# A change to a kernel

A Trainium2 kernel in raw Bass. Each change is traced through the code before it is run; then its result is given, and at the end why.

## The inputs

From the reference program:

~~~python
kernel_name = 'mk_sandwich_d1_jaxref_r4_669de5'
~~~

The reference program's inputs, by name, type and shape:

~~~text
L0_attn_x: float32 [1, 4096, 256]
L0_attn_w_qkv: float32 [256, 768]
L0_attn_b_qkv: float32 [768]
L0_attn_w_proj: float32 [256, 256]
L0_attn_b_proj: float32 [256]
L0_ffn_q_proj_w: float32 [128, 256]
L0_ffn_router_w: float32 [48, 128]
L0_ffn_aux_keys: float32 [1024, 128]
L0_ffn_aux_values: float32 [1024, 256]
L0_ffn_reliability_mask: float32 [1024]
L0_ffn_unc_w1: float32 [64, 256]
L0_ffn_unc_b1: float32 [64]
L0_ffn_unc_w2: float32 [1, 64]
L0_ffn_unc_b2: float32 [1]
L0_ffn_gate_w1: float32 []
L0_ffn_gate_bias: float32 []
~~~

## The kernel

This version passes the check below. Parts that the changes do not touch are left out, as marked.

~~~python
from contextlib import ExitStack
import concourse.bass as bass
from concourse import mybir
F32 = mybir.dt.float32
BF16 = mybir.dt.bfloat16
F32R = mybir.dt.float32r
ALU = mybir.AluOpType
ACT = mybir.ActivationFunctionType
AX = mybir.AxisListType
P = 128
CH = 512
EPS = 1e-5
# ... lines 13 to 18 left out
def sandwich_kernel(nc, x, w_qkv, b_qkv, w_proj, b_proj, q_proj_w, router_w, aux_keys, aux_values,
                    reliability_mask, unc_w1, unc_b1, unc_w2, unc_b2, gate_w1, gate_bias, out):
    _, T, C = x.shape
    H = 16
    D = C // H
    NT = T // P
    NC = T // CH
    TPC = CH // P
    CC = C // P
    BOT = q_proj_w.shape[0]
    RD = router_w.shape[0]
    N = aux_keys.shape[0]
    NV = N // P
    F1 = unc_w1.shape[0]
    SCALE = float(D) ** -0.5
    RSQ = float(RD) ** -0.5
# ... lines 35 to 38 left out
    KG = NT
# ... lines 40 to 45 left out
    QH = CH // 2
    SRING = 3
    S_BANK = [4, 5, 6]
# ... lines 49 to 63 left out
    def s_bank(it, at):
        return S_BANK[(RING * it + at) % SRING]
    W3_LOADS = 14
    LOAD_EVERY = 4
    RUS = 64
    MASKROW = RD
    assert D == 16 and H % NB == 0 and C == 256 and T == 4096 and BOT == P and RD < RUS and N == 1024
    x_t = x[0].rearrange("(t p) c -> p t c", p=P)
    out_t = out[0].rearrange("(t p) c -> p t c", p=P)
    parts_dram = nc.dram_tensor("qk_parts", (2, 2, C, T), F32, kind="Internal").ap()
    with ExitStack() as ctx:
        def sb(name, shape, dt=F32):
            return ctx.enter_context(nc.sbuf_tensor(name, shape, dt))
        def sem(name):
            return ctx.enter_context(nc.semaphore(name))
        ps = ctx.enter_context(nc.psum_tensor("ps", [P, 8, CH], F32))
        x_sb = sb("x_sb", [P, NT, C])
        v_all = sb("v_all", [P, NT * C])
        attn = sb("attn", [P, NT * C])
        work = sb("work", [P, 6656])
        q_at = nc.sbuf_base
        q_stack = sb("q_stack", [P, NB, T], F32R)
        k_at = nc.sbuf_base
# ... lines 87 to 92 stand in the diff
        o_sb = sb("o_sb", [P, QH])
        ident = sb("ident", [P, P])
        ident_bf = sb("ident_bf", [P, P], BF16)
        comb_sb = sb("comb_sb", [P, 2, 4, D + 1])
        stats = sb("stats", [P, TPC, 6])
        mv = sb("mv", [P, TPC, 2])
        rstd = sb("rstd", [P, TPC])
        veps = sb("veps", [P, TPC])
        minus_half = sb("minus_half", [P, TPC])
        partial = sb("partial", [P, TPC, 4])
        negmax = sb("negmax", [P, TPC])
        nm_rest = sb("nm_rest", [P, 2, TPC])
# ... lines 105 to 110 stand in the diff
        qk_f32 = k_raw[:, 0:4 * CH].rearrange("p (g t) -> p g t", g=4)
        bv = work[:, 3584:4096].rearrange("p (a c) -> p a c", a=2)
        bqk = work[:, 4096:4100]
        xnT = attn[:, 0:NC * CC * CH].rearrange("p (c k t) -> p c k t", c=NC, k=CC)
        v_src = [work[:, 1024 * b:1024 * (b + 1)].rearrange("p (k t) -> p k t", k=CC) for b in range(2)]
# ... lines 116 to 122 stand in the diff
        picked_flat = [q_raw[:, 1024 * (b + 2):1024 * (b + 3)] for b in range(2)]
        wts_flat = [k_raw[:, 1024 * b:1024 * (b + 1)] for b in range(2)]
        picked = [v.rearrange("p (a n) -> p a n", a=2) for v in picked_flat]
        wts = [v.rearrange("p (a n) -> p a n", a=2) for v in wts_flat]
        values = k_raw[:, 4096:6144].rearrange("p (v c) -> p v c", v=NV)
        rkT = k_raw[:, 6144:7168]
# ... lines 129 to 137 left out
        ones = q_raw[:, 7232:7360]
        small = q_raw[:, 7360:7424]
        rbias, u2w, u2b, gw, gb = (small[:, i:i + 1] for i in range(5))
        lvs, lvm, lvr = (small[:, i:i + 1] for i in range(5, 8))
        nbias, wsum, wrec = (small[:, i:i + TPC] for i in range(8, 8 + 3 * TPC, TPC))
        lv, learned, gate, gtmp = (q_raw[:, i:i + NT] for i in range(7424, 7424 + 4 * NT, NT))
# ... lines 144 to 146 left out
        hvar = q_raw[:, 7664:7664 + NT]
# ... lines 148 to 150 left out
        def sc_banks(n):
            first = 0 if n == 0 else 4 if n % 2 else 6
            return ps[:, first:first + 2, :]
        PIECES = [(c, 0, TPC) for c in range(NC - 1)] + [(NC - 1, 0, 2), (NC - 1, 2, TPC)]
        GATES = [(0, NC // 2 + 1), (NC // 2 + 1, NC - 1), (NC - 1, NC)]
        attn_rows = attn[:, :].rearrange("p (t c) -> p t c", c=C)
# ... lines 157 to 197 left out
        dve_passed = sem("dve_passed")
        pool_passed = sem("pool_passed")
        pe_passed = sem("pe_passed")
        w3_in = sem("w3_in")
# ... lines 202 to 207 stand in the diff
        y_psum = sem("y_psum")
        y_own = sem("y_own")
        y_evac = sem("y_evac")
        var_ready = sem("var_ready")
        rs_ready = sem("rs_ready")
        h_ready = sem("h_ready")
        hT_psum = sem("hT_psum")
# ... lines 215 to 220 stand in the diff
        sc_psum = sem("sc_psum")
        top_ready = sem("top_ready")
        picked_ready = sem("picked_ready")
        e_ready = sem("e_ready")
        w_sum = sem("w_sum")
        wr_ready = sem("wr_ready")
        wT_psum = sem("wT_psum")
        wT_ready = sem("wT_ready")
        agg_psum = sem("agg_psum")
        agg_ready = sem("agg_ready")
        lv_ready = sem("lv_ready")
        lv_own = sem("lv_own")
        lvt_ready = sem("lvt_ready")
# ... lines 234 to 238 left out
        g_a = sem("g_a")
# ... lines 240 to 251 left out
        def _(sp):
            for c in range(NC):
                sp.dma_start(x_sb[:, TPC * c:TPC * (c + 1), :], x_t[:, TPC * c:TPC * (c + 1), :]).then_inc(x_in[min(c, 2)], 16)
            with sp.Fori(0, NC) as c:
                for g in range(4):
                    sp.wait_ge(split_done, c * 4 + (g + 1 + CREDIT[split_done]))
                    dst = parts_dram[g // 2, :, (g % 2) * P:(g % 2 + 1) * P, bass.ds(c * CH, CH)]
                    sp.dma_start(dst.rearrange("r f t -> f r t"), qk_part[:, g, :, :]).then_inc(parts_out[g], 16)
            def load_first(slots, done):
                for n in slots:
                    for stack, qk, part in ((k_stack, 1, SLOT_K[n]), (q_stack, 0, SLOT_Q[n])):
                        sp.dma_start(stack[SLOT_ROW[n]:SLOT_ROW[n] + D, 1, 0:T].bitcast(F32),
                                     parts_dram[qk, part, 0:D, :]).then_inc(done, 16)
            def load_stack(h, b, after):
                for n, (row, pq, pk) in enumerate(zip(SLOT_ROW, SLOT_Q, SLOT_K)):
                    for m, (stack, qk, part) in enumerate(((k_stack, 1, pk), (q_stack, 0, pq))):
                        sp.wait_ge(pv_done, after + (2 * n + m) * LOAD_EVERY)
                        sp.dma_start(stack[row:row + D, b, 0:T].bitcast(F32), parts_dram[qk, part, h * D:(h + 1) * D, :]
# ... lines 270 to 280 left out
            for dst, src in (
# ... lines 282 to 287 left out
                (u1w[0:F1, :], unc_w1),
                (rbias[RUS:RUS + F1, :], unc_b1.rearrange("(f a) -> f a", a=1)),
                (u2w[RUS:RUS + F1, :], unc_w2.rearrange("a f -> f a")),
                (u2b, unc_b2.partition_broadcast(P)),
                (gw, gate_w1.partition_broadcast(P)),
                (gb, gate_bias.partition_broadcast(P)),
                (rkT[MASKROW:MASKROW + 1, :], reliability_mask.rearrange("(a n) -> a n", a=1)),
# ... lines 295 to 297 left out
            for p, (c, lo, hi) in enumerate(PIECES):
# ... lines 299 to 302 left out
                sp.dma_start(out_t[:, TPC * c + lo:TPC * c + hi, :], res[c % 2][:, lo:hi, :]).then_inc(out_done[c % 2], 16)
            for b in range(2):
                sp.wait_ge(out_done[b], 16 * sum(c % 2 == b for c, _, _ in PIECES))
        @block.gpsimd
        def _(pool):
            pool.dma_start(wqkv, w_qkv.rearrange("(k p) n -> p k n", p=P)).then_inc(wqkv_in, 16)
            pool.dma_start(bqk, b_qkv[0:2 * C].rearrange("(g p) -> p g", p=P), allow_slow_non_contiguous=True).then_inc(w_in, 16)
            for a in range(2):
                pool.dma_start(bv[:, a, :], b_qkv[2 * C:3 * C].partition_broadcast(P)).then_inc(w_in, 16)
# ... lines 312 to 325 left out
            def powers(n, own, rs):
                pool.sem_inc(pool_passed, 1)
                pool.tensor_scalar(veps[:, 0:TPC], mv[:, 0:TPC, 1], EPS, None, ALU.add).then_inc(own, 1)
# ... lines 329 to 348 left out
            with pool.Fori(0, NC) as c:
                for j in range(2):
                    pool.wait_ge(v_evac, c * 2 + (j + 1 + CREDIT[v_evac]))
                    pair = v_rows[:, bass.ds(c * TPC + 2 * j, 2), :]
                    pool.tensor_tensor(pair, pair, bv, ALU.add).then_inc(v_biased, 1)
            pool.wait_ge(v_biased, 2 * NC)
            copy_v(0, 1)
            def split_max(mi):
# ... lines 357 to 361 left out
                pool.tensor_tensor(nm_rest[:, 0, :], negmax[:, :], nm_parts[:, :, 0], ALU.subtract).then_inc(pool_own, 1)
# ... lines 363 to 366 left out
                pool.tensor_tensor(nm_rest[:, 1, :], nm_rest[:, 0, :], nm_parts[:, :, 1], ALU.subtract).then_inc(pool_own, 1)
# ... lines 368 to 383 left out
            pool.memset(rkT, 0.0).then_inc(w3_init, 1)
            pool.memset(ones, 1.0).then_inc(w3_init, 1)
            pool.memset(wcat, 0.0).then_inc(w3_init, 1)
            pool.memset(rbias, 0.0).then_inc(w3_init, 1)
            pool.wait_ge(w3_init, 4)
            pool.affine_select(out=rbias, in_=rbias, compare_op=ALU.not_equal, fill=float(RD) ** 0.5, base=-MASKROW,
# ... lines 390 to 396 left out
            def normed_variance(c):
                pool.wait_ge(rs_ready, c * 2 + 2)
                pool.tensor_tensor(veps[:, :], rstd[:, :], rstd[:, :], ALU.mult).then_inc(hv_own, 1)
                pool.wait_ge(hv_own, c + 1)
                pool.tensor_tensor(hvar[:, TPC * c:TPC * (c + 1)], veps[:, :], mv[:, :, 1], ALU.mult).then_inc(hv_done, 1)
# ... lines 402 to 404 left out
            def result_powers(p):
                c, lo, hi = PIECES[p]
# ... lines 407 to 409 left out
                pool.tensor_scalar(veps[:, lo:hi], o_mv[:, b, lo:hi, 1], EPS, None, ALU.add).then_inc(o_pow, 1)
                pool.wait_ge(o_pow, p * 2 + 1)
                pool.tensor_tensor(o_rstd[:, b, lo:hi], veps[:, lo:hi], minus_half[:, lo:hi], ALU.pow).then_inc(o_pow, 1)
                pool.wait_ge(o_pow, p * 2 + 2)
                pool.tensor_tensor(o_shift[:, b, lo:hi], o_nmean[:, b, lo:hi], o_rstd[:, b, lo:hi],
                                   ALU.mult).then_inc(o_rs, 1)
            def add_result(p):
                c, lo, hi = PIECES[p]
# ... lines 418 to 421 left out
                pool.tensor_tensor(res[c % 2][:, lo:hi, :], o2[c % 4][:, lo:hi, :], x_sb[:, TPC * c + lo:TPC * c + hi, :],
                                   ALU.add).then_inc(res_ready, 1)
            result_powers(0)
            for p in range(1, len(PIECES)):
# ... lines 426 to 428 left out
        def _(act):
            act.wait_ge(primed, 1)
            act.activation(lead[:, :], ident[:, 0:1], ACT.Copy)
            def move_xnT(c):
                act.wait_ge(t_ready, c + 1)
                act.activation(xnT[:, bass.ds(c, 1), :, :].rearrange("p a k t -> p (a k) t"), ps[:, 0:2, :],
                               ACT.Copy).then_inc(xnT_ready, 1)
            def evacuate_qk(c, g):
# ... lines 437 to 439 left out
                act.activation(qk_f32[:, g, :], ps[:, 2 + g, :], ACT.Identity,
                               bias=bqk[:, g:g + 1]).then_inc(f_ready, 1)
                act.activation(qk_part[:, g, 0, :].bitcast(F32R), ps[:, 2 + g, :], ACT.Identity,
                               bias=bqk[:, g:g + 1]).then_inc(f_ready, 1)
# ... lines 444 to 452 left out
            def copy_xnT(c, b):
                act.wait_ge(v_ready, c * 2 + (CREDIT[v_ready] - 2))
                act.activation(v_src[b], xnT[:, bass.ds(c, 1), :, :].rearrange("p a k t -> p (a k) t"),
                               ACT.Copy).then_inc(vsrc_ready, 1)
            def evacuate_v(c):
                for j in range(2):
                    act.wait_ge(v_ready, c * 2 + (j + 1 + CREDIT[v_ready]))
                    act.activation(v_rows[:, bass.ds(c * TPC + 2 * j, 2), :],
                                   ps[:, 4 + j, :].rearrange("p (a c) -> p a c", a=2), ACT.Copy).then_inc(v_evac, 1)
# ... lines 462 to 469 left out
            def move_max_row(b, c, n, m):
                act.wait_ge(mrow_ready, n + 1 + CREDIT[mrow_ready])
                bank = s_bank(n // 2 - 1, row_at[m]) if n >= 2 else S_BANK[(m - 2) % SRING]
                act.activation(q_stack[MROW:MROW + MROWS, b, bass.ds(c * CH, CH)], ps[0:MROWS, bank, :],
                               ACT.Copy).then_inc(mrow_done, 1)
            def exponential(g, a, it):
# ... lines 476 to 478 left out
                bank = s_bank(it, score_at[2 * g + a])
                act.activation(probs[:, g % DEPTH, a, :], ps[:, bank, :], ACT.Exp, scale=SCALE).then_inc(exp_done, 1)
            def move_comb(it, bank):
                act.wait_ge(comb_ready, it + 1)
                act.wait_ge(comb_used, it + CREDIT[comb_used])
                act.activation(comb_sb[:, :, :, :], ps[:, bank, 0:2 * P].rearrange("p (i a e) -> p i a e", i=2, a=4)[:, :, :, 0:D + 1],
                               ACT.Copy).then_inc(comb_in, 1)
            def move_aT(c):
                act.wait_ge(aT_psum, c + 1)
                act.activation(aT[:, :, :], ps[:, 0:2, :], ACT.Copy).then_inc(aT_ready, 1)
            def move_hT(c):
                act.wait_ge(hT_psum, c + 1)
# ... lines 491 to 497 stand in the diff
                act.activation(o_sb[:, :], ps[:, O_BANK, 0:QH], ACT.Copy).then_inc(o_evac, 1)
            def attend(it, next_row, moves={}):
                for g in range(LAG, KG):
# ... lines 501 to 523 left out
            attend(ITS - 1, None, {8: lambda: move_aT(0), 12: lambda: move_aT(1), 16: lambda: move_aT(2),
                                   20: lambda: move_aT(3), 24: lambda: move_aT(4), 26: lambda: move_hT(0),
                                   28: lambda: move_ru(0)})
# ... lines 527 to 534 stand in the diff
                    act.wait_ge(wT_psum, n - 1)
                act.activation(wts[n % 2], sc_banks(n), ACT.Exp,
                               bias=nbias[:, n % TPC:n % TPC + 1], scale=RSQ).then_inc(e_ready, 1)
            def move_wT(n):
                act.wait_ge(wT_psum, n + 1)
# ... lines 540 to 545 stand in the diff
            def gate_exp(batch, of, after, n):
                lo, hi = (TPC * c for c in GATES[batch])
                act.wait_ge(after, n)
                act.activation(gtmp[:, lo:hi], of[:, lo:hi], ACT.Exp, scale=-1.0).then_inc(g_e, 1)
            def normalise(p):
                c, lo, hi = PIECES[p]
                act.wait_ge(o_rs, p + 1)
                for i in range(lo, hi):
# ... lines 554 to 559 stand in the diff
            exponentials(1)
# ... lines 561 to 571 stand in the diff
                    move_aT(c + 5)
                gelu(c + 1)
# ... lines 574 to 608 stand in the diff
            def tile_stats(src, n, own, mv_tiles=mv, lo=0, hi=TPC):
                dve.sem_inc(dve_passed, 1)
                for i in range(lo, hi):
# ... lines 612 to 615 left out
                for i in range(lo, hi):
# ... lines 617 to 622 left out
            def norm_chunk(c):
                dve.wait_ge(rstd_done, c + 1)
                for i in range(TPC):
                    dve.tensor_scalar(xn[:, i, :], x_tile(c, i), mv[:, i, 0:1], rstd[:, i:i + 1],
                                      ALU.subtract, ALU.mult).then_inc(xn_ready, 1)
            def split(c, g):
                dve.wait_ge(f_ready, c * 8 + (2 * (g + 1) + CREDIT[f_ready]))
                dve.tensor_tensor(qk_part[:, g, 1, :].bitcast(F32R), qk_f32[:, g, :], qk_part[:, g, 0, :],
                                  ALU.subtract).then_inc(split_done, 1)
# ... lines 632 to 652 left out
            def combine_used(it, pair, h):
# ... lines 654 to 656 left out
                dve.tensor_tensor(attn_pairs[:, pair, h, :, :, :], comb_sb[:, :, :, 0:D],
                                  rinv[:, :, :].unsqueeze(3).to_broadcast([P, 2, 4, D]), ALU.mult).then_inc(comb_used, 1)
# ... lines 659 to 673 left out
                                          negate=True).then_inc(negmax_ready, 1)
            def h_tile(c, i):
                return v_rows[:, c * TPC + i, :]
# ... lines 677 to 683 stand in the diff
                                  bproj, ALU.add).then_inc(y_evac, 1)
            def projected_stats(c):
                dve.wait_ge(y_evac, 2 * c + 2)
# ... lines 687 to 689 left out
            def add_block(c):
                dve.wait_ge(rs_ready, 2 * c + 1)
                for i in range(TPC):
                    last = dve.tensor_scalar(h_tile(c, i), h_tile(c, i), mv[:, i, 0:1], rstd[:, i:i + 1],
                                             ALU.subtract, ALU.mult)
# ... lines 695 to 697 left out
                dve.tensor_tensor(xc, xc, v_rows[:, TPC * c:TPC * (c + 1), :], ALU.add).then_inc(y_own, 1)
# ... lines 699 to 701 left out
            def norm_block(c):
                dve.wait_ge(rs_ready, 2 * c + 2)
                for i in range(TPC):
                    last = dve.tensor_scalar(h_tile(c, i), block_x(c, i), mv[:, i, 0:1], rstd[:, i:i + 1],
                                             ALU.subtract, ALU.mult)
                last.then_inc(h_ready, 1)
            def take_top(n):
                i = n % TPC
                sc = sc_banks(n)
                dve.wait_ge(sc_psum, n + 1)
                dve.sem_inc(dve_passed, 1)
                dve.max(top8[:, i, :], sc).then_inc(top_ready, 1)
                dve.wait_ge(top_ready, n + 1)
                dve.tensor_scalar(nbias[:, i:i + 1], top8[:, i, 0:1], -RSQ, None, ALU.mult)
# ... lines 716 to 721 stand in the diff
                                         op0=ALU.is_equal, op1=ALU.mult,
# ... lines 723 to 736 stand in the diff
                dve.tensor_scalar(lvm, ps[:, 3, 0:1], 1.0 / T, 1e-6, ALU.mult, ALU.add).then_inc(lvt_used, 1)
                dve.wait_ge(lvt_used, 1)
                dve.reciprocal(lvr, lvm).then_inc(g_own, 1)
                dve.wait_ge(g_own, 1)
                dve.tensor_scalar(lv, lv, lvr, 0.5, ALU.mult, ALU.mult).then_inc(g_own, 1)
            def gate_argument(batch):
                lo, hi = (TPC * c for c in GATES[batch])
                own = 2 + 6 * batch
                dve.wait_ge(g_own, own)
                dve.wait_ge(g_e, 2 * batch + 1)
                dve.tensor_scalar(gtmp[:, lo:hi], gtmp[:, lo:hi], 1.0, None, ALU.add).then_inc(g_own, 1)
                dve.wait_ge(g_own, own + 1)
                dve.reciprocal(gate[:, lo:hi], gtmp[:, lo:hi]).then_inc(g_own, 1)
                dve.wait_ge(g_own, own + 2)
                dve.scalar_tensor_tensor(out=lv[:, lo:hi], in0=gate[:, lo:hi], scalar=2.5, in1=lv[:, lo:hi],
                                         op0=ALU.mult, op1=ALU.add).then_inc(g_own, 1)
                dve.wait_ge(g_own, own + 3)
                dve.tensor_scalar(lv[:, lo:hi], lv[:, lo:hi], 0.0, 5.0, ALU.max, ALU.min).then_inc(g_own, 1)
                dve.wait_ge(g_own, own + 4)
                dve.tensor_scalar(gate[:, lo:hi], lv[:, lo:hi], gw, gb, ALU.mult, ALU.add).then_inc(g_a, 1)
            def gate_value(batch):
                lo, hi = (TPC * c for c in GATES[batch])
                own = 6 + 6 * batch
                dve.wait_ge(g_e, 2 * batch + 2)
                dve.tensor_scalar(gtmp[:, lo:hi], gtmp[:, lo:hi], 1.0, None, ALU.add).then_inc(g_own, 1)
# ... lines 762 to 768 stand in the diff
                    dve.wait_ge(res_ready, c - 3)
                dve.wait_ge(agg_ready, TPC * c + hi)
                for i in range(lo, hi):
                    n = c * TPC + i
# ... lines 773 to 778 stand in the diff
                dve.tensor_scalar(o_nmean[:, b, lo:hi], o_mv[:, b, lo:hi, 0], -1.0, None, ALU.mult).then_inc(o_var, 1)
            for c in range(AHEAD):
                row_max(c, range(16), None)
# ... lines 782 to 786 left out
            dve.tensor_copy(keysT.rearrange("p (a n) -> p a n", a=2), ps[:, 0:2, :]).then_inc(w3_e, 1)
            dve.tensor_copy(routT, ps[:, 2, 0:RD]).then_inc(w3_e, 1)
            dve.tensor_copy(wcat[:, :, RUS:RUS + F1], ps[:, 2, P:P + CC * F1].rearrange("p (k n) -> p k n", k=CC)
# ... lines 790 to 795 stand in the diff
            projected(0, 0)
            projected(0, 1)
            projected_stats(0)
            add_block(0)
            block_stats(0)
            projected(1, 0)
            norm_block(0)
            projected(1, 1)
            projected_stats(1)
            add_block(1)
            projected(2, 0)
            block_stats(1)
            projected(2, 1)
            norm_block(1)
            projected_stats(2)
            add_block(2)
            projected(3, 0)
            block_stats(2)
            projected(3, 1)
            norm_block(2)
# ... lines 816 to 842 stand in the diff
                take_top(n + 4)
                tile_turn(n + 3)
                block_stats(ahead)
                keep_learned(c + 1)
                take_top(n + 5)
            n = 4 * TPC
            tile_turn(n)
            norm_block(NC - 1)
# ... lines 851 to 908 stand in the diff
            dve.tensor_tensor(res[c % 2][:, lo:hi, :], o2[c % 4][:, lo:hi, :], x_sb[:, TPC * c + lo:TPC * c + hi, :],
                              ALU.add).then_inc(last_ready, 1)
        @block.tensor
        def _(pe):
# ... lines 913 to 927 left out
            def project_v(c, b, j):
                pe.wait_ge(vsrc_ready, c + 1)
                pe.wait_ge(v_evac, c * 2 + (j + 1))
                for a in range(2):
                    i = 2 * j + a
                    for k in range(CC):
                        last = pe.matmul(ps[:, 4 + j, C * a:C * (a + 1)], v_src[b][:, k, P * i:P * (i + 1)],
                                         wqkv[:, k, 2 * C:3 * C], start=(k == 0), stop=(k == CC - 1))
# ... lines 936 to 953 left out
            def max_half(k, e, mi, b1, c, slot):
                if e == 0:
                    pe.wait_ge(max_used, mi * 16 + k + 1)
                last = pe.matmul(ps[:, 2 * slot + e, :],
                                 q_stack[HALF:HALF + ROWS, b1, c * CH + (k // 4) * P:c * CH + (k // 4 + 1) * P],
                                 k_stack[HALF:HALF + ROWS, b1, CH * (2 * (k % 4) + e):CH * (2 * (k % 4) + e + 1)],
# ... lines 960 to 962 left out
            def bank_free(it, at, rows=True):
                what, n = ring[at - SRING]
                if what == "row" and not rows:
                    what, n = ring[at - 2 * SRING]
                if what == "score":
                    pe.wait_ge(exp_done, it * (2 * KG) + (n + 1 - (2 * KG if at < SRING else 0) + CREDIT[exp_done]))
# ... lines 969 to 972 left out
                return s_bank(it, at)
            def score(g, a, it, b, j, rows):
                if g == 0:
                    pe.wait_ge(mrow_done, it * 2 + (a + 1 + CREDIT[mrow_done]))
                bank = bank_free(it, score_at[2 * g + a], rows)
                at = j * (2 * CH) + a * CH
                pe.matmul(ps[:, bank, :], k_stack[0:HALF, b, P * g:P * (g + 1)],
                          q_stack[0:HALF, b, at:at + CH], start=True, stop=True).then_inc(s_ready, 1)
# ... lines 981 to 989 left out
            def combine(it, bank):
                pe.wait_ge(o_evac, it + 1)
                for i in range(2):
                    last = pe.transpose(ps[:, bank, P * i:P * (i + 1)], o_sb[:, P * i:P * (i + 1)], ident[:, :])
                last.then_inc(comb_ready, 1)
            def max_row(n, bank):
                pe.wait_ge(nmparts_ready, n + 1 + CREDIT[nmparts_ready])
                for i in range(TPC):
                    last = pe.matmul(ps[0:MROWS, bank, P * i:P * (i + 1)], nm_parts[:, i, :], ident_bf[:, :],
                                     start=True, stop=True)
                last.then_inc(mrow_ready, 1)
            def step(g, it, b, j, ahead, before):
                p = LEAD + g
                for a in range(2):
                    score(g, a, it, b, j, bool(ahead))
                    if p // 16 < len(ahead):
                        max_half(p % 16, a, it * 2 + (AHEAD + p // 16), *ahead[p // 16], p % 2)
                if before:
                    weighted_values(*before)
            def attend(it, b, j, ahead, following, extra={}):
                for g in range(LAG, KG):
                    step(g, it, b, j, ahead, (g - LAG, it, b) if g > LAG + 1 else None)
# ... lines 1012 to 1014 left out
                    if g == COMB_STEP:
                        combine(it, bank_free(it, comb_at, bool(ahead)))
# ... lines 1017 to 1062 left out
            def transpose_weights():
# ... lines 1064 to 1067 left out
                for k in range(CC):
                    pe.transpose(ps[:, 2, P + F1 * k:P + F1 * (k + 1)], u1w[0:F1, P * k:P * (k + 1)], ident[0:F1, 0:F1])
                pe.transpose(ps[:, 2, 0:RD], routw[0:RD, :], ident[0:RD, 0:RD]).then_inc(w3_t, 1)
            def route_weights():
                pe.wait_ge(w3_e, 3)
                for a in range(2):
                    pe.matmul(ps[0:RD, a, :], routT, keysT[:, CH * a:CH * (a + 1)], start=True, stop=True)
# ... lines 1075 to 1078 left out
            def attn_transpose(c, free, n):
                pe.wait_ge(free, n)
                pe.wait_ge(comb_used, ITS - PAIRS + 2 + c // 2 + CREDIT[comb_used])
                transpose_chunk(attn_rows[:, TPC * c:TPC * (c + 1), :], aT_psum)
            def project_out(c, j, bank, free, n):
                pe.wait_ge(aT_ready, c + 1)
                pe.wait_ge(free, n)
                for a in range(2):
                    i = 2 * j + a
                    for k in range(CC):
                        last = pe.matmul(ps[:, bank, C * a:C * (a + 1)], aT[:, k, P * i:P * (i + 1)], wproj[:, k, :],
                                         start=(k == 0), stop=(k == CC - 1))
                last.then_inc(y_psum, 1)
            def norm_transpose(c, free, n):
                pe.wait_ge(free, n)
                pe.wait_ge(h_ready, c + 1)
                transpose_chunk(v_rows[:, TPC * c:TPC * (c + 1), :], hT_psum)
            def route(c, free, n):
# ... lines 1097 to 1100 left out
                last.then_inc(r_psum, 1)
            def learn(c, bank, free, n):
                pe.wait_ge(free, n)
                pe.wait_ge(u_ready, c + 1)
                for i in range(TPC):
                    last = pe.matmul(ps[:, bank, i:i + 1], g1T[RUS:RUS + F1, P * i:P * (i + 1)], u2w[RUS:RUS + F1, :],
# ... lines 1107 to 1119 stand in the diff
                pe.wait_ge(w_sum, n + 1)
                for v in range(NV):
                    last = pe.transpose(ps[:, v // 4, P * (v % 4):P * (v % 4 + 1)], wts_flat[n % 2][:, P * v:P * (v + 1)],
                                        ident[:, :])
                last.then_inc(wT_psum, 1)
# ... lines 1125 to 1131 stand in the diff
                    last = pe.matmul(ps[:, 2, 0:C], wT[n % 2][:, v, :], values[:, v, :],
                                     start=(v == 0), stop=(v == NV - 1))
                last.then_inc(agg_psum, 1)
            attend_head(H - 1, 0, True)
            attend(ITS - 2, 0, PAIRS - 2, chunks_ahead(0, PAIRS - 2, True), (0, PAIRS - 1, []))
            attend(ITS - 1, 0, PAIRS - 1, [], None,
                   {2: transpose_weights, 5: route_weights,
                    7: lambda: attn_transpose(0, w3_e, 4),
                    9: lambda: project_out(0, 0, 2, w3_e, 5),
                    10: lambda: project_out(0, 1, 3, w3_e, 5),
                    11: lambda: attn_transpose(1, aT_ready, 1),
                    13: lambda: project_out(1, 0, 2, y_evac, 1),
                    14: lambda: project_out(1, 1, 3, y_evac, 2),
                    15: lambda: attn_transpose(2, aT_ready, 2),
                    17: lambda: project_out(2, 0, 2, y_evac, 3),
                    18: lambda: project_out(2, 1, 3, y_evac, 4),
                    19: lambda: attn_transpose(3, aT_ready, 3),
                    21: lambda: project_out(3, 0, 2, y_evac, 5),
                    22: lambda: project_out(3, 1, 3, y_evac, 6),
                    23: lambda: attn_transpose(4, aT_ready, 4),
                    25: lambda: norm_transpose(0, aT_ready, 5),
                    27: lambda: route(0, y_evac, 8),
# ... lines 1154 to 1190 stand in the diff
                if ahead + 1 < NC:
                    attn_transpose(ahead + 1, wT_ready, n + 2)
                aggregate(n)
                if ahead + 1 < NC:
                    transpose_picked(n + 2, aT_ready, ahead + 2)
                else:
# ... lines 1197 to 1203 stand in the diff
                    lookup_scores(n + 5)
                aggregate(n + 2)
            aggregate(NT - 1)
INPUTS = ["L0_attn_x", "L0_attn_w_qkv", "L0_attn_b_qkv", "L0_attn_w_proj", "L0_attn_b_proj", "L0_ffn_q_proj_w",
          "L0_ffn_router_w", "L0_ffn_aux_keys", "L0_ffn_aux_values", "L0_ffn_reliability_mask", "L0_ffn_unc_w1",
          "L0_ffn_unc_b1", "L0_ffn_unc_w2", "L0_ffn_unc_b2", "L0_ffn_gate_w1", "L0_ffn_gate_bias"]
def kernel(**inputs):
# ... lines 1211 to 1222 left out
    result = run_bass_kernel_spmd(nc, [arrays], core_ids=[0])
    return result.results[0]["out"]
~~~

## The check

Each version is built for the chip and then run in the instruction-level simulator with its race detector on. The run must end, and the outputs must be finite and agree with the reference within bounds. A version can fail by a data race, a semaphore race, a deadlock, NaN or inf, wrong values, a read of memory that it has not written, or a refusal by the build. The simulator fills memory that was never written with NaN and refuses most reads of bytes that still belong to an earlier tile. The race detector takes semaphore waits and drains, with what follows from them, as order. Queue order serves between TensorE's matmuls and transposes, except in the row-tile case below; on another engine it does not order a compute instruction's write after an earlier compute instruction's read, whatever the distance. It also counts as data races, when nothing orders them, two engines on one PSUM bank and 32-partition quadrant, reads included; two matmuls from different row tiles of one tiling mode into one bank and quadrant; and two Pool instructions in which different Q7 cores both read or both write the same 16 partitions, the cores being counted from each operand's start partition. A wait on an engine's compute instruction covers its earlier compute instructions. Most reads of SBUF or PSUM bytes last written under another tensor's name are refused, padding included.

## Change 1, to the kernel above

~~~diff
--- before.py
+++ after.py
@@ -87,6 +87,7 @@
         k_stack = sb("k_stack", [P, NB, T], F32R)
         q_raw = nc.alloc_sbuf_tensor_at("q_raw", [P, NB * T], F32, offset=q_at)
         k_raw = nc.alloc_sbuf_tensor_at("k_raw", [P, NB * T], F32, offset=k_at)
+        rk_parts = nc.alloc_sbuf_tensor_at("rk_parts", [P, 2, N], F32R, offset=q_at + 4 * T)
         qk_part = nc.alloc_sbuf_tensor_at("qk_part", [P, 4, 2, CH], F32, offset=q_at)
         v_head = sb("v_head", [P, NB, NT, 32])
         aT = sb("aT", [P, CC, CH])
@@ -105,6 +106,7 @@
         nm_parts = sb("nm_parts", [P, TPC, MROWS], BF16)
         rinv = sb("rinv", [P, 2, 4])
         lead = sb("lead", [P, 1])
+        ru = sb("ru", [P, CH], F32R)
         v_rows = v_all[:, :].rearrange("p (t c) -> p t c", c=C)
         xn = work[:, 0:1024].rearrange("p (t c) -> p t c", t=TPC)
         wqkv = work[:, 2048:3584].rearrange("p (k n) -> p k n", k=CC)
@@ -116,7 +118,6 @@
         probs = work[:, 0:DEPTH * 2 * CH].rearrange("p (r j t) -> p r j t", r=DEPTH, j=2)
         v_head_flat = v_head[:, :, :, :].rearrange("p b t d -> p (b t d)")
         hT = work[:, 5120:6144].rearrange("p (k t) -> p k t", k=CC)
-        ru = work[:, 6144:6656]
         g1T = k_raw[:, 2048:2560]
         o2 = [work[:, 1024 * b:1024 * (b + 1)].rearrange("p (t c) -> p t c", t=TPC) for b in range(4)]
         res = [v.rearrange("p (t c) -> p t c", t=TPC) for v in (k_raw[:, 2560:3584], v_head_flat[:, 0:1024])]
@@ -202,6 +203,7 @@
         w3_init = sem("w3_init")
         w3_t = sem("w3_t")
         w3_e = sem("w3_e")
+        rk_own = sem("rk_own")
         pow_own = sem("pow_own")
         aT_psum = sem("aT_psum")
         aT_ready = sem("aT_ready")
@@ -215,6 +217,7 @@
         hT_ready = sem("hT_ready")
         r_psum = sem("r_psum")
         r_ready = sem("r_ready")
+        low_ready = sem("low_ready")
         u_ready = sem("u_ready")
         l_psum = sem("l_psum")
         l_ready = sem("l_ready")
@@ -491,7 +494,7 @@
                 act.activation(hT, ps[:, 0:2, :], ACT.Copy).then_inc(hT_ready, 1)
             def move_ru(c):
                 act.wait_ge(r_psum, c + 1)
-                act.activation(ru, ps[:, 3, :], ACT.Identity, bias=rbias).then_inc(r_ready, 1)
+                act.activation(ru[0:RUS, :], ps[0:RUS, 3, :], ACT.Identity, bias=rbias[0:RUS, :]).then_inc(r_ready, 1)
             def move_o(it):
                 act.wait_ge(pv_done, it * KG + (KG + CREDIT[pv_done]))
                 act.wait_ge(comb_ready, it + 1)
@@ -527,8 +530,9 @@
             def gelu(c):
                 if c > 0:
                     act.wait_ge(l_psum, c)
-                act.wait_ge(r_ready, c + 1)
-                act.activation(g1T[RUS:RUS + F1, :], ru[RUS:RUS + F1, :], ACT.Gelu).then_inc(u_ready, 1)
+                act.wait_ge(r_psum, c + 1)
+                act.activation(g1T[RUS:RUS + F1, :], ps[RUS:RUS + F1, 3, :], ACT.Gelu, bias=rbias[RUS:RUS + F1, :]
+                               ).then_inc(u_ready, 1)
             def exponentials(n):
                 act.wait_ge(picked_ready, n + 1)
                 if n >= 2:
@@ -540,6 +544,11 @@
                 if n >= 2:
                     act.wait_ge(agg_psum, n - 1)
                 act.activation(wT2[n % 2], ps[:, 0:2, :], ACT.Copy).then_inc(wT_ready, 1)
+            def keep_agg(n):
+                act.wait_ge(agg_psum, n + 1)
+                act.wait_ge(wr_ready, n + 1)
+                act.activation(attn_rows[:, n, :], ps[:, 2, 0:C], ACT.Copy, scale=wrec[:, n % TPC:n % TPC + 1]
+                               ).then_inc(agg_ready, 1)
             def log_variance():
                 act.wait_ge(hv_done, NC)
                 act.activation(lv, hvar, ACT.Ln, bias=1.0).then_inc(lv_ready, 1)
@@ -554,6 +563,11 @@
                     last = act.activation(o2[c % 4][:, i, :], o2[c % 4][:, i, :], ACT.Identity,
                                           bias=o_shift[:, c % 4, i:i + 1], scale=o_rstd[:, c % 4, i:i + 1])
                 last.then_inc(z_ready, 1)
+            def tile_end(n):
+                if n >= 1:
+                    keep_agg(n - 1)
+                if n + 2 < NT:
+                    exponentials(n + 2)
             exponentials(0)
             move_comb(ITS, S_BANK[2])
             gelu(0)
@@ -561,11 +575,19 @@
             for c in range(NC - 1):
                 n = c * TPC
                 move_wT(n)
-                move_hT(c + 1)
+                if c < 4:
+                    move_hT(c + 1)
                 if c == 4:
                     log_variance()
                     gate_exp(0, learned, l_ready, GATES[0][1])
-                exponentials(n + 2)
+                if c == 5:
+                    gate_exp(1, learned, l_ready, GATES[1][1])
+                if c >= 4:
+                    keep_agg(n - 1)
+                    move_hT(c + 1)
+                    exponentials(n + 2)
+                else:
+                    tile_end(n)
                 move_wT(n + 1)
                 move_ru(c + 1)
                 if c + 5 < NC:
@@ -574,35 +596,36 @@
                 if c == 4:
                     gate_exp(0, gate, g_a, 1)
                 if c == 6:
-                    gate_exp(1, gate, g_a, 2)
-                exponentials(n + 3)
+                    normalise(2)
+                tile_end(n + 1)
                 move_wT(n + 2)
                 if c == 5:
                     normalise(0)
                 if c == 6:
                     normalise(3)
-                exponentials(n + 4)
+                    gate_exp(1, gate, g_a, 2)
+                tile_end(n + 2)
                 move_wT(n + 3)
                 if c == 5:
                     normalise(1)
-                    gate_exp(1, learned, l_ready, GATES[1][1])
                 if c == 6:
-                    normalise(4)
-                exponentials(n + 5)
-                if c == 5:
-                    normalise(2)
+                    gate_exp(2, learned, l_ready, GATES[2][1])
+                tile_end(n + 3)
             n = (NC - 1) * TPC
             move_wT(n)
+            tile_end(n)
+            move_wT(n + 1)
+            normalise(4)
+            tile_end(n + 1)
+            move_wT(n + 2)
+            gate_exp(2, gate, g_a, 3)
+            tile_end(n + 2)
+            move_wT(n + 3)
             normalise(5)
-            gate_exp(2, learned, l_ready, GATES[2][1])
-            exponentials(n + 2)
-            move_wT(n + 1)
-            gate_exp(2, gate, g_a, 3)
-            exponentials(n + 3)
-            move_wT(n + 2)
+            tile_end(n + 3)
             normalise(6)
-            move_wT(n + 3)
             normalise(7)
+            keep_agg(NT - 1)
             normalise(8)
         @block.vector
         def _(dve):
@@ -677,7 +700,7 @@
             def block_x(c, i):
                 return x_sb[:, c * TPC + i, :]
             def projected(c, j):
-                bank = 2 + j if c < 4 else 3
+                bank = 2 + j if c <= 4 else 3
                 dve.wait_ge(y_psum, 2 * c + j + 1)
                 at = c * TPC + 2 * j
                 dve.tensor_tensor(v_rows[:, at:at + 2, :], ps[:, bank, :].rearrange("p (a c) -> p a c", a=2),
@@ -716,6 +739,8 @@
                 dve.match_replace(picked[n % 2], top8[:, i, :], sc, TAKEN).then_inc(picked_ready, 1)
             def weigh(n):
                 i = n % TPC
+                if n >= TPC:
+                    dve.wait_ge(agg_ready, n - TPC + 1)
                 dve.wait_ge(e_ready, n + 1)
                 dve.wait_ge(picked_ready, n + 1)
                 dve.scalar_tensor_tensor(out=wts_flat[n % 2], in0=picked_flat[n % 2], scalar=TAKEN, in1=wts_flat[n % 2],
@@ -723,14 +748,13 @@
                                          accum_out=wsum[:, i:i + 1]).then_inc(w_sum, 1)
                 dve.wait_ge(w_sum, n + 1)
                 dve.reciprocal(wrec[:, i:i + 1], wsum[:, i:i + 1]).then_inc(wr_ready, 1)
-            def keep_agg(n):
-                dve.wait_ge(agg_psum, n + 1)
-                dve.wait_ge(wr_ready, n + 1)
-                dve.tensor_scalar(attn_rows[:, n, :], ps[:, 2, 0:C], wrec[:, n % TPC:n % TPC + 1], None,
-                                  ALU.mult).then_inc(agg_ready, 1)
+            def route_low(c):
+                dve.wait_ge(r_ready, c + 1)
+                dve.scalar_tensor_tensor(out=ru[RUS:P, :], in0=ps[0:RUS, 3, :], scalar=rbias[0:RUS, :],
+                                         in1=ru[0:RUS, :].bitcast(F32), op0=ALU.add, op1=ALU.subtract).then_inc(low_ready, 1)
             def keep_learned(c):
                 dve.wait_ge(l_psum, c + 1)
-                dve.tensor_scalar(learned[:, TPC * c:TPC * (c + 1)], ps[:, 2 if c == 0 else 3, 0:TPC], u2b, None,
+                dve.tensor_scalar(learned[:, TPC * c:TPC * (c + 1)], ps[:, 3, 0:TPC], u2b, None,
                                   ALU.add).then_inc(l_ready, 1)
             def mean_log():
                 dve.wait_ge(lvt_ready, 1)
@@ -762,7 +786,7 @@
                 dve.wait_ge(g_own, own + 1)
                 dve.reciprocal(gate[:, lo:hi], gtmp[:, lo:hi]).then_inc(g_own, 1)
                 dve.wait_ge(g_own, own + 2)
-            def result(p):
+            def result_sum(p):
                 c, lo, hi = PIECES[p]
                 b = c % 4
                 if c >= 4 and lo == 0:
@@ -773,6 +797,9 @@
                     last = dve.scalar_tensor_tensor(out=o2[b][:, i, :], in0=attn_rows[:, n, :], scalar=gate[:, n:n + 1],
                                                     in1=h_tile(c, i), op0=ALU.mult, op1=ALU.add)
                 last.then_inc(o_own, 1)
+            def result_stats(p):
+                c, lo, hi = PIECES[p]
+                b = c % 4
                 dve.wait_ge(o_own, 3 * p + 1)
                 tile_stats(lambda i: o2[b][:, i, :], 3 * p + 1, o_own, o_mv[:, b, :, :], lo, hi).then_inc(o_own, 1)
                 dve.wait_ge(o_own, 3 * p + 3)
@@ -790,6 +817,13 @@
                             ).then_inc(w3_e, 1)
             dve.wait_ge(w3_t, 2)
             dve.tensor_copy(rkT[0:RD, :].rearrange("p (a n) -> p a n", a=2), ps[0:RD, 0:2, :]).then_inc(w3_e, 1)
+            dve.wait_ge(w3_e, 4)
+            for at in (0, RUS):
+                dve.tensor_copy(rk_parts[at:at + RUS, 0, :], rkT[0:RUS, :]).then_inc(rk_own, 1)
+            dve.wait_ge(rk_own, 2)
+            for at in (0, RUS):
+                dve.tensor_tensor(rk_parts[at:at + RUS, 1, :], rkT[0:RUS, :], rk_parts[0:RUS, 0, :].bitcast(F32),
+                                  ALU.subtract).then_inc(rk_own, 1)
             dve.tensor_copy(wcat[:, :, 0:RD], ps[:, 2, 2 * P:3 * P].rearrange("p (k n) -> p k n", k=CC)[:, :, 0:RD]
                             ).then_inc(w3_e, 1)
             combine_used(ITS - 1, PAIRS - 2, H - 1)
@@ -816,27 +850,27 @@
             projected_stats(3)
             add_block(3)
             block_stats(3)
+            route_low(0)
             take_top(0)
             combine_used(ITS, PAIRS - 1, H - 1)
-            norm_block(3)
             weigh(0)
+            take_top(1)
             keep_learned(0)
-            take_top(1)
+            projected(4, 0)
             def tile_turn(n):
-                if n >= 2:
-                    keep_agg(n - 2)
                 if n + 1 < NT:
                     weigh(n + 1)
             for c in range(4):
                 n, ahead = c * TPC, c + 4
                 tile_turn(n)
+                norm_block(ahead - 1)
                 if c > 0:
-                    norm_block(ahead - 1)
-                projected(ahead, 0)
+                    projected(ahead, 0)
                 take_top(n + 2)
                 tile_turn(n + 1)
                 projected(ahead, 1)
                 projected_stats(ahead)
+                route_low(c + 1)
                 take_top(n + 3)
                 tile_turn(n + 2)
                 add_block(ahead)
@@ -851,58 +885,67 @@
             dve.wait_ge(lv_ready, 1)
             dve.reduce_sum(lvs, lv, axis=AX.X).then_inc(lv_own, 1)
             take_top(n + 2)
+            mean_log()
             tile_turn(n + 1)
-            mean_log()
             gate_argument(0)
+            route_low(5)
             take_top(n + 3)
             tile_turn(n + 2)
             gate_value(0)
             take_top(n + 4)
             tile_turn(n + 3)
-            result(0)
             keep_learned(5)
+            result_sum(0)
             take_top(n + 5)
             n = 5 * TPC
             tile_turn(n)
-            result(1)
+            result_stats(0)
+            result_sum(1)
             take_top(n + 2)
             tile_turn(n + 1)
+            result_stats(1)
+            route_low(6)
             take_top(n + 3)
             tile_turn(n + 2)
-            result(2)
+            result_sum(2)
             take_top(n + 4)
             tile_turn(n + 3)
             keep_learned(6)
             take_top(n + 5)
             n = 6 * TPC
             tile_turn(n)
-            gate_argument(1)
+            result_stats(2)
+            result_sum(3)
             take_top(n + 2)
             tile_turn(n + 1)
-            result(3)
+            result_stats(3)
+            route_low(7)
             take_top(n + 3)
             tile_turn(n + 2)
-            result(4)
+            gate_argument(1)
+            result_sum(4)
             take_top(n + 4)
             tile_turn(n + 3)
+            keep_learned(7)
             gate_value(1)
-            keep_learned(7)
             take_top(n + 5)
             n = 7 * TPC
             tile_turn(n)
-            result(5)
+            result_stats(4)
             take_top(n + 2)
             tile_turn(n + 1)
             gate_argument(2)
             take_top(n + 3)
             tile_turn(n + 2)
-            result(6)
+            result_sum(5)
+            result_stats(5)
             gate_value(2)
-            tile_turn(n + 3)
-            keep_agg(NT - 2)
-            result(7)
-            keep_agg(NT - 1)
-            result(8)
+            result_sum(6)
+            result_stats(6)
+            result_sum(7)
+            result_stats(7)
+            result_sum(8)
+            result_stats(8)
             c, lo, hi = PIECES[-1]
             dve.wait_ge(out_done[c % 2], 16 * (c // 2))
             dve.wait_ge(z_ready, len(PIECES))
@@ -1107,13 +1150,16 @@
                                      start=True, stop=True)
                 last.then_inc(l_psum, 1)
             def lookup_scores(n):
-                pe.wait_ge(r_ready, n // TPC + 1)
+                pe.wait_ge(low_ready, n // TPC + 1)
+                if n == 0:
+                    pe.wait_ge(rk_own, 4)
                 if n >= 3:
                     pe.wait_ge(e_ready, n - 1)
                 i = n % TPC
                 for a in range(2):
-                    last = pe.matmul(sc_banks(n)[:, a, :], ru[0:RUS, P * i:P * (i + 1)],
-                                     rkT[0:RUS, CH * a:CH * (a + 1)], start=True, stop=True)
+                    for part in range(2):
+                        last = pe.matmul(sc_banks(n)[:, a, :], ru[:, P * i:P * (i + 1)],
+                                         rk_parts[:, part, CH * a:CH * (a + 1)], start=(part == 0), stop=(part == 1))
                 last.then_inc(sc_psum, 1)
             def transpose_picked(n, free, count):
                 pe.wait_ge(free, count)
@@ -1125,7 +1171,7 @@
             def aggregate(n):
                 pe.wait_ge(wT_ready, n + 1)
                 if n == 0:
-                    pe.wait_ge(l_ready, 1)
+                    pe.wait_ge(y_evac, 9)
                 else:
                     pe.wait_ge(agg_ready, n)
                 for v in range(NV):
@@ -1154,37 +1200,44 @@
                     30: lambda: lookup_scores(0)})
             lookup_scores(1)
             combine(ITS, S_BANK[2])
-            learn(0, 2, y_evac, 7)
+            project_out(4, 0, 2, y_evac, 7)
             pe.wait_ge(comb_in, ITS + 1)
             for c in range(NC):
                 n, ahead = c * TPC, c + 4
                 if c == 0:
-                    transpose_picked(n, e_ready, 1)
+                    transpose_picked(n, aT_ready, 5)
                 else:
                     transpose_picked(n, wT_ready, n)
                 lookup_scores(n + 2)
                 if ahead < NC:
                     if c == 0:
-                        project_out(ahead, 0, 3, r_ready, 1)
+                        learn(0, 3, low_ready, 1)
                     else:
                         project_out(ahead, 0, 3, l_ready, c + 1)
-                if c + 1 < NC:
                     norm_transpose(c + 1, wT_ready, n + 1)
                 if c > 0:
                     aggregate(n - 1)
+                if ahead == NC:
+                    pe.wait_ge(l_ready, c + 1)
+                    pe.wait_ge(lv_own, 1)
+                    pe.matmul(ps[:, 3, 0:1], ones, lvs, start=True, stop=True).then_inc(lvt_ready, 1)
+                if NC <= ahead and c + 1 < NC:
+                    norm_transpose(c + 1, wT_ready, n + 1)
+                    lookup_scores(n + 3)
                 if ahead < NC:
-                    project_out(ahead, 1, 3, y_evac, 2 * ahead + 1)
+                    if c == 0:
+                        project_out(ahead, 1, 3, l_ready, 1)
+                    else:
+                        project_out(ahead, 1, 3, y_evac, 2 * ahead + 1)
                 if c + 1 < NC:
                     transpose_picked(n + 1, hT_ready, c + 2)
                 else:
                     transpose_picked(n + 1, wT_ready, n + 1)
-                lookup_scores(n + 3)
+                if ahead < NC or c + 1 == NC:
+                    lookup_scores(n + 3)
                 if ahead < NC:
                     route(c + 1, y_evac, 2 * ahead + 2)
                 elif ahead == NC:
-                    pe.wait_ge(l_ready, c + 1)
-                    pe.wait_ge(lv_own, 1)
-                    pe.matmul(ps[:, 3, 0:1], ones, lvs, start=True, stop=True).then_inc(lvt_ready, 1)
                     route(c + 1, lvt_used, 1)
                 elif c + 1 < NC:
                     route(c + 1, l_ready, c + 1)
@@ -1197,7 +1250,7 @@
                     transpose_picked(n + 2, wT_ready, n + 2)
                 if c + 1 < NC:
                     lookup_scores(n + 4)
-                    learn(c + 1, 3, r_ready, c + 2)
+                    learn(c + 1, 3, low_ready, c + 2)
                 aggregate(n + 1)
                 transpose_picked(n + 3, wT_ready, n + 3)
                 if c + 1 < NC:
~~~

### Trace

Step 1. The diff, in order.
- `rk_parts` [P, 2, N] F32R is aliased at `q_at + 4 * T`. `ru` becomes its own F32R tensor, and the `work` slice is dropped.
- Semaphores `rk_own` and `low_ready` are added.
- ACT: `move_ru` narrows to rows 0:64. `gelu` reads PSUM bank 3 directly and waits on `r_psum`. `keep_agg` moves here from DVE. `tile_end` is new, and the tile loop and tail are reordered (move_hT, gate_exp, normalise).
- DVE: `projected` uses bank 2 for (4, 0). `weigh` waits on `agg_ready`. `route_low` is new, `keep_learned` always reads bank 3, and `result` is split in two. The `rk_parts` hi/lo build is new, and the chunk schedule is reordered.
- PE: `lookup_scores` does two accumulating matmuls per bank. `aggregate(0)` waits on `y_evac` 9. `learn(0)` moves to bank 3 and `project_out(4, 0)` to bank 2. The log-variance matmul and lookup(n+3) move earlier for c >= 4.

Step 2. `rk_parts` starts 16384 bytes into `q_raw`, which is element 4096, and ends at 6144. The printed `picked_flat` covers 2048:4096, and `ones` starts at 7232. What else lies in 4096:6144 is in the left-out lines 129 to 137, so overlap there is undecided. The first write follows `dve.wait_ge(w3_e, 4)`. `lookup_scores(0)` waits for `rk_own` 4, which is all four writes. The second pair reads `rk_parts[0:RUS, 0, :]` after `rk_own` 2, under the same name.

Step 3. Space, in bytes per partition. x_sb, v_all and attn take 98304, work 26624, the two stacks 65536, v_head 8192, aT 4096 and o_sb 1024. ident, ident_bf and comb_sb take 1312, the small tiles about 350, and ru 2048. The sum is about 207486 against about 212,800, which leaves about 5 KiB, so the new `ru` fits.

Step 4. Does the split compute the same product? `ru[0:64]` holds the rounded high part. `ru[64:128]` holds (ps + bias) - high, from ALU.add then ALU.subtract. Part 0 of `rk_parts` is high on both halves and part 1 is low on both halves. The K = 128 pair therefore gives (hi + lo)(hi + lo). `start=(part == 0)` opens each bank once, and the two banks are separate groups. `route_low` has one PSUM input, which is legal for VectorE. The arithmetic holds.

Step 5. Bank 3 sharing. `move_ru` and `route_low` both read quadrants 0 and 1, and `dve.wait_ge(r_ready, c + 1)` orders them. `gelu` reads quadrants 2 and 3 and may overlap `route_low`; the Trainium skill's PSUM page says different quadrants of a bank run clean. `learn` then writes bank 3 after `low_ready` c+1 and `u_ready` c+1, so both readers are finished.

Step 6. `ru` reuse: `move_ru(c + 1)` waits for `r_psum` c+2. PE issues `lookup_scores(n + 3)` before `route(c + 1)` in both the ahead < NC and the ahead >= NC arrangement, and MATMULs complete in program order. The old rows are consumed first.

Step 7. `wrec` now crosses engines. `weigh(n)` for n >= 4 waits for `agg_ready` n-3, meaning `keep_agg(n - 4)` is done, so the overwrite is ordered. `keep_agg` waits for `wr_ready` n+1 before its scale operand is read.

Step 8. First trip, c = 0.
- PE: transpose_picked(0) (`w_sum` 1), lookup(2), learn(0) (`low_ready` 1, `u_ready` 1), norm_transpose(1), project_out(4, 1) (`l_ready` 1), transpose_picked(1), lookup(3) (`e_ready` 2), then route(1) (`y_evac` 10).
- DVE reaches keep_learned(0) after weigh(0) and take_top(1). It does projected(4, 0) for `y_evac` 9 and later projected(4, 1) for 10.
- ACT: gelu(0), exponentials(1), move_wT(0), move_hT(1), exponentials(2), move_wT(1), move_ru(1), move_aT(5), gelu(1), keep_agg(0).
- aggregate(0) needs `y_evac` 9 and aggregate(1) needs `agg_ready` 1; both arrive. The trip ends with no cycle.

Step 9. Trip c = 4, n = 16. ACT: move_wT(16), log_variance, then `gate_exp(0, learned, l_ready, GATES[0][1])`. NC = 4096 / 512 = 8, so GATES = [(0, 5), (5, 7), (7, 8)] and the wait is `l_ready` >= 5. keep_learned(4) was issued in the DVE loop's c = 3 trip and its learn(4) in PE's c = 3, so this is met. PE's earlier `lv_own` wait needs only DVE's reduce_sum after `lv_ready`, ahead of any later PE result. mean_log now precedes tile_turn(17) and depends on the matmul that PE issues directly after that wait. This trip advances.

Step 10. Trip c = 5, n = 20. ACT runs move_wT(20), then the added `if c == 5: gate_exp(1, learned, l_ready, GATES[1][1])`. Which value does it wait for? GATES[1][1] is NC - 1 = 7, so `act.wait_ge(l_ready, 7)`. `l_ready` rises by one per `keep_learned(c)`, so 7 requires keep_learned(6).
- keep_learned(6) does `dve.wait_ge(l_psum, 7)`.
- `l_psum` 7 comes from learn(6), issued by PE at c = 5 as `learn(c + 1, 3, low_ready, c + 2)`.
- learn(6) does `pe.wait_ge(u_ready, c + 1)`, here 7.
- `u_ready` 7 comes only from gelu(6), which ACT issues as `gelu(c + 1)` later in this same c = 5 trip.

ACT is in order and stands at the wait in front of gelu(6). Before that point only gelu(0) to gelu(5) have run, so `u_ready` is 6, `l_psum` at most 6 and `l_ready` at most 6.

Step 11. Could something else raise `l_ready`? The only printed increment is in `keep_learned`, and the count agrees with `project_out(ahead, 0, 3, l_ready, c + 1)`, one per chunk. The removed call stood after `move_wT(n + 3)` of c = 5, behind gelu(6), where the same 7 was reachable. A second blocker agrees: move_ru(6) also sits behind the wait, so `r_ready` 7 never arrives for route_low(6), and `low_ready` 7 never arrives.

Step 12. Remaining places. `gate_exp(2, learned, l_ready, 8)` sits at c = 6 after gelu(7) and exponentials(28), so its position is sound. The g_e order 1 to 6 is kept, and `g_own` still takes six per batch in the same order.

Step 13. Ranking. The unseen contents of `q_raw` 4096:6144 are only an open point. The cycle ACT `l_ready` 7 → DVE `l_psum` 7 → PE `u_ready` 7 → ACT gelu(6) is certain on every schedule. The forecast is that the kernel stops in the fifth chunk's turn, with ACT, DVE and PE waiting on each other.

Verdict before the run: it deadlocks (chance of passing: 3 in 100).

### Result

The version deadlocked.

~~~text
DeadlockException: Deadlock detected!
simulate(): machine quiescent with 6 timeline(s) still parked — deadlock:
  Core 0: ACT waits for DVE, DVE waits for ACT.
  The program has branches, so an instruction said to be still to come may never run.
  Core 0: ACT is stuck at I-12366 (Activation, kernel.py:558): l_ready (Sem170) is 6 and must be >= 7. DVE I-18295 (TensorScalarPtr, kernel.py:757) would add 1, but comes 33 instructions after I-18245, where DVE is stuck; 1 more instruction would add to it.
  Core 0: DVE is stuck at I-18245 (EventSemaphore, just before kernel.py:746): e_ready (Sem174) is 22 and must be >= 23. ACT I-12374 (Activation, kernel.py:540) would add 1, but comes 5 instructions after I-12366, where ACT is stuck; 9 more instructions would add to it.
  Core 0: PL is stuck at I-972 (EventSemaphore, just before kernel.py:413): o_var (Sem191) is 1 and must be >= 2. DVE I-18262 (TensorScalarPtr, kernel.py:806) would add 1, but comes 13 instructions after I-18245, where DVE is stuck; 7 more instructions would add to it.
  Core 0: PE is stuck at I-45397 (EventSemaphore, just before kernel.py:1168): hT_ready (Sem164) is 6 and must be >= 7. ACT I-12371 (Activation, kernel.py:494) would add 1, but comes 3 instructions after I-12366, where ACT is stuck; 1 more instruction would add to it.
  Core 0: SP is stuck at I-498 (DMACopy, kernel.py:306): res_ready (Sem195) is 0 and must be >= 1. PL I-980 (TensorTensor, kernel.py:425) would add 1, but comes 5 instructions after I-972, where PL is stuck; 7 more instructions would add to it.
~~~

## Trying a fix

Step 10 found this: ACT's `l_ready` 6 against 7 is the added `gate_exp(1, learned, l_ready, GATES[1][1])`, ahead of `gelu(6)`. DVE's `e_ready` 22 against 23 is `exponentials(22)`, behind it too. The call must follow both, before `gate_exp(1, gate, g_a, 2)`; after `normalise(1)` serves.

~~~diff
--- before.py
+++ after.py
@@ -581,6 +581,4 @@
                     log_variance()
                     gate_exp(0, learned, l_ready, GATES[0][1])
-                if c == 5:
-                    gate_exp(1, learned, l_ready, GATES[1][1])
                 if c >= 4:
                     keep_agg(n - 1)
@@ -609,4 +607,5 @@
                 if c == 5:
                     normalise(1)
+                    gate_exp(1, learned, l_ready, GATES[1][1])
                 if c == 6:
                     gate_exp(2, learned, l_ready, GATES[2][1])
~~~

At the new place ACT has issued `gelu(6)`, `move_ru(6)` and `exponentials(24)`, so DVE can pass `weigh(24)` and reach `keep_learned(6)`. The call stays third among the `g_e` increments, and no count or space total moves. The turns for c = 6 and 7 trace without a cycle. What remains is what the stop hid: a late race, or an overlap of `rk_parts` with left-out views of `q_raw`. Chance of passing: 80 in 100.

The patched version passed the check.

The run confirms that the moved call ends the deadlock; the patched version was not run on a chip. It cures the fault: the wait for 7 now comes where its increment can arrive. It gives up only the earlier place of this one call, and the rest of the change stands. "The call must follow both" is true but incomplete: `keep_learned(6)` also comes after `weigh(24)`, so the call must follow `exponentials(24)` as well.

## Why change 1 failed

The rule comes from the code and the message: an in-order engine must not wait for a count whose increment needs, through any engine, an instruction that the same engine issues behind the wait.

Before the change the call stood after `move_wT(n + 3)` of the same turn, which put everything that `keep_learned(6)` needs in front of it.

The Trainium skill's hang page names unsatisfiable semaphore waits as a cause, so a chip would hang too.

The trace in hindsight. The forecast of a deadlock was right, and step 10 decided it. Step 13 is false in "stops in the fifth chunk's turn": c = 5 counts from zero, so it is the sixth turn. Step 1 is too wide in "for c >= 4": the log-variance matmul runs only at c = 4, and `lookup_scores(n + 3)` moves earlier only for c = 4 to 6, since `c + 1 == NC` keeps it in its old place at c = 7. The forecast does not rest on that. The cycle of step 13 through `l_psum` and `u_ready` is a true dependency, but the message shows DVE parked sooner, at `e_ready` 23, a wait the trace did not list. The failing run shows that steps 8 and 9 were right to find no stop in their turns. Step 12's view of `gate_exp(2, ...)` holds: the patched version keeps that call in its changed place and passed. The open point in step 2 on `q_raw` 4096:6144 rested on left-out lines; the patched version keeps `rk_parts` there, and the check found no fault.

To carry over. When a wait is added or moved on an in-order engine, or other work is moved behind it, find the increment that reaches its value and check that nothing this increment needs, on any engine, is issued by the same engine behind the wait.
